# A change to a kernel

A Trainium2 kernel in Tile for eight cores. Each change is traced through the code before it is run; then its result is given, and at the end why.

## The inputs

From the reference program:

~~~python
kernel_name = 'mk_adaln_ffn_d1_seqx_r8_59e4d1'
~~~

The reference program's inputs, by name, type and shape, before any split over the cores:

~~~text
x: bfloat16 [16, 128, 256]
cond_2048: bfloat16 [16, 256]
L0_cond_ada_w: bfloat16 [256, 1536]
L0_cond_ada_b: bfloat16 [1536]
L0_cond_qkv_w: bfloat16 [256, 6144]
L0_cond_qkv_b: bfloat16 [6144]
L0_cond_out_w: bfloat16 [2048, 256]
L0_cond_out_b: bfloat16 [256]
L0_cond_ffn_w1: bfloat16 [256, 1024]
L0_cond_ffn_b1: bfloat16 [1024]
L0_cond_ffn_w2: bfloat16 [1024, 256]
L0_cond_ffn_b2: bfloat16 [256]
L0_ffn_attn_norm_w: bfloat16 [256]
L0_ffn_q_w: bfloat16 [2048, 256]
L0_ffn_k_w: bfloat16 [512, 256]
L0_ffn_v_w: bfloat16 [512, 256]
L0_ffn_o_w: bfloat16 [256, 2048]
L0_ffn_q_norm_w: bfloat16 [128]
L0_ffn_k_norm_w: bfloat16 [128]
L0_ffn_ffn_norm_w: bfloat16 [256]
L0_ffn_gate_w: bfloat16 [8, 256]
L0_ffn_wg: bfloat16 [8, 176, 256]
L0_ffn_wu: bfloat16 [8, 176, 256]
L0_ffn_wd: bfloat16 [8, 256, 176]
~~~

## The kernel

This version passes the check below. Parts that the changes do not touch are left out, as marked.

~~~python
import heapq
import numpy as np
from contextlib import ExitStack
import concourse.bass as bass
from concourse import mybir
BF = mybir.dt.bfloat16
H = mybir.dt.float16
F32 = mybir.dt.float32
ACT = mybir.ActivationFunctionType
ALU = mybir.AluOpType
AX = mybir.AxisListType
CORES = ("core_a", "core_b", "hbm")
EPS = 1e-6
NEG = -1e30
def input_shard_spec():
    return {"x": (CORES, None, None), "cond_2048": (CORES, None)}
def tables():
    t = np.arange(128, dtype=np.float64)
    f = 1.0 / (1000000.0 ** (np.arange(0, 128, 2, dtype=np.float64) / 128))
    ang = np.outer(t, f)
    c, s = np.cos(ang), np.sin(ang)
    cos = np.concatenate([c, c], 1)
# ... lines 23 to 30 left out
    def __init__(self, name, tag=None, tile=None, ready=0.0, keep=0):
        self.name, self.tag, self.tile, self.ready = name, tag, tile, ready
        self.writers, self.readers = [], []
        self.slot = None
        self.keep = keep
class Step:
    def __init__(self, idx, alts, r, w, bias, table):
        self.idx, self.alts, self.r, self.w, self.bias, self.table = idx, alts, r, w, bias, table
        self.deps, self.succ = set(), set()
        self.label = ""
class Sched:
    LAT = 200.0
    def __init__(self):
        self.steps, self.tags, self.label = [], {}, ""
    def tag(self, name, slots):
        self.tags[name] = slots
    def step(self, alts, r=(), w=(), rw=(), bias=0.0, table=None):
        s = Step(len(self.steps), alts, list(r) + list(rw), list(w) + list(rw), bias, table)
        s.label = self.label
        for v in s.r:
            s.deps.update(v.writers)
        self.steps.append(s)
        for v in s.w:
            v.writers.append(s.idx)
        for v in s.r:
            if v not in rw:
                v.readers.append(s.idx)
        return s
    TICK = 8192 / 2.4
    FILL = 0.6
    PHASE = 1620.0
    def pe_run(self, t, cols):
        t += self.PHASE
        k = int(t // self.TICK)
        while True:
            while len(self.ticks) <= k:
                full = self.ticks[-1][0] >= 3060
                self.ticks.append([0.0, (self.ticks[-1][1] + 1) if full else 0])
            st = self.ticks[k][1]
            rate = 1.2 if st == 0 else (2.4 if st == 1 else 1.95)
            left = max((k + 1) * self.TICK - t, 0.0)
            if cols <= left * rate:
                self.ticks[k][0] += cols
                t += cols / rate
                break
            self.ticks[k][0] += left * rate
            cols -= left * rate
            k += 1
            t = k * self.TICK
        return t - self.PHASE
    def run(self):
        self.ticks = [[0.0, 0]]
        self.pe_run(650.0, 5 * 512.0)
        n = len(self.steps)
        for s in self.steps:
            for d in s.deps:
                self.steps[d].succ.add(s.idx)
        prio = [0.0] * n
        for s in reversed(self.steps):
            c = min(a[1] for a in s.alts)
            prio[s.idx] = c + max([prio[j] + self.LAT for j in s.succ], default=s.bias)
        for s in self.steps:
            if s.label[:1] in ("f", "m") or len(s.label) == 3 and s.label[:2] == "a2":
                prio[s.idx] += self.BONUS
        labels = sorted({s.label for s in self.steps})
        which = np.array([labels.index(s.label) for s in self.steps])
        for seed, amp, share, grouped in self.PERT:
            rs = np.random.RandomState(seed)
            m = len(labels) if grouped else n
            d = amp * rs.standard_normal(m) * (rs.random_sample(m) < share)
            prio = list(np.array(prio) + (d[which] if grouped else d))
        left = [len(s.deps) for s in self.steps]
        end, eng_of = [None] * n, [None] * n
        free = {}
        slots = {t: [[0.0, sl] for sl in sl_list] for t, sl_list in self.tags.items()}
        nread = {}
        ready = {s.idx for s in self.steps if left[s.idx] == 0}
        order = []
        tableset = ['exp']
        while ready:
            cand = {}
            for i in sorted(ready):
# ... lines 113 to 123 left out
                for a in s.alts:
                    e, cost = a[0], a[1]
                    t = max(base, free.get(e, 0.0))
                    for d in s.deps:
                        t = max(t, end[d] + (self.LAT if eng_of[d] != e else 60.0))
# ... lines 129 to 133 left out
            for e, lst in cand.items():
                t0 = min(c[0] for c in lst) + self.WIN
                c = max((c for c in lst if c[0] <= t0), key=lambda c: (prio[c[2]] - c[0] * 0.001 - c[4] * self.TPEN, -c[2]))
                if best is None or c[1] < best[1]:
                    best = c
# ... lines 139 to 153 left out
            if e == "P":
# ... lines 155 to 158 left out
                if nf and ok:
# ... lines 160 to 164 left out
                    t = max(t, fe)
                end[i] = self.pe_run(t, cost * 2.4)
            else:
                end[i] = t + cost + pen
            eng_of[i] = e
            free[e] = end[i]
            ready.discard(i)
            order.append((t, len(order), i, fn))
# ... lines 173 to 191 left out
        self.busy = {}
        for s in self.steps:
            a = [x for x in s.alts if x[0] == eng_of[s.idx]][0]
            self.busy[eng_of[s.idx]] = self.busy.get(eng_of[s.idx], 0) + a[1]
        return [(i, fn) for _, _, i, fn in order]
    WIN = 100.0
    PERT = ((45573, 50.0, 0.1, 1), (78632, 50.0, 0.3, 1), (12330, 100.0, 0.02, 0), (28638, 1500.0, 0.02, 0), (25967, 100.0, 0.1, 0), (71672, 200.0, 0.3, 0), (57722, 400.0, 0.1, 1))
    BONUS = 0.0
    TPEN = 1.0
    AW = 1.0
def kernel(tc, ins, outs):
    nc = tc.nc
    V, S, T, G, SP = nc.vector, nc.scalar, nc.tensor, nc.gpsimd, nc.sync
    I = ins
    tab_np, sel_np = tables()
    tab_d = nc.inline_tensor(tab_np, name="ropetab")
    sel_d = nc.inline_tensor(sel_np.astype(np.float16), name="selexp")
    INV = float(128 ** -0.5)
    sc = Sched()
    es = ExitStack()
    with es:
        W = es.enter_context(tc.sbuf_pool(name="w", bufs=1))
        A = es.enter_context(tc.sbuf_pool(name="a", bufs=1))
        PS = es.enter_context(tc.psum_pool(name="ps", bufs=1))
        es.enter_context(tc.manual_schedule())
        rows = lambda name: I[name][:].rearrange("(a p) -> a p", p=128)
        x = A.tile([128, 2, 256], BF, name="x")
        SP.dma_start(out=x[:], in_=I["x"].rearrange("b t d -> t b d"))
        s1 = A.tile([16, 128], BF, name="s1")
        S.dma_start(out=s1[0:4, :], in_=I["cond_2048"][:, :].rearrange("b (k p) -> (b k) p", p=128))
        G.dma_start(out=s1[4:16, :], in_=rows("L0_cond_ada_b"))
        ada_w = I["L0_cond_ada_w"][:, :].rearrange("(k p) c -> p k c", p=128)
        adaw0 = W.tile([128, 2, 512], BF, name="adaw0")
        SP.dma_start(out=adaw0[:], in_=ada_w[:, :, 0:512])
        s2 = A.tile([48, 128], BF, name="s2")
        s3 = A.tile([21, 128], BF, name="s3")
        S.dma_start(out=s2[0:48, :], in_=rows("L0_cond_qkv_b"))
        qkv_w = I["L0_cond_qkv_w"][:, :].rearrange("(k p) c -> p k c", p=128)
        wq, wk, wv = [], [], []
        for g in range(4):
            for lst, off, nm in ((wq, 0, "q"), (wk, 2048, "k"), (wv, 4096, "v")):
                t = W.tile([128, 2, 512], BF, name=f"w{nm}{g}")
# ... lines 234 to 239 left out
        warm = A.tile([128, 1], F32, name="warm")
        warm2 = A.tile([128, 1], F32, name="warm2")
        nhalf = A.tile([128, 32], F32, name="nhalf")
        zt = A.tile([128, 128], BF, name="zt")
        V.memset(zt[:], 0.0)
        V.memset(nhalf[:], -0.5)
        rowb = A.tile([128, 2048], BF, name="rowb")
        V.memset(rowb[:], 0.0)
        ones1 = A.tile([128, 128], BF, name="ones1")
        V.memset(ones1[:], 1.0)
        S.activation(out=warm[:], in_=nhalf[:, 0:1], func=ACT.Exp)
        identb = A.tile([128, 128], BF, name="identb")
# ... lines 252 to 254 left out
        mask = A.tile([128, 4, 128], BF, name="mask")
        ident = A.tile([128, 128], H, name="ident")
        V.tensor_copy(out=ident[:], in_=identb[:])
        perm = A.tile([128, 128], H, name="perm")
        V.tensor_copy(out=perm[:, 0:64], in_=identb[:, 64:128])
        V.tensor_copy(out=perm[:, 64:128], in_=identb[:, 0:64])
        sel = A.tile([128, 128], H, name="sel")
        G.memset(sel[:], 0.0)
        cTs = [A.tile([128, 128], H, name=f"cT{b}") for b in range(2)]
        for b in range(2):
            G.memset(cTs[b][:], 0.0)
        def filler(tl, k):
            for _ in range(k):
                T.matmul(out=tl[:].rearrange("p (a c) -> p a c", a=4), lhsT=zt[:], rhs=zt[:].unsqueeze(1).to_broadcast([128, 4, 128]), start=True, stop=True)
        sc.filler = filler
        onesh = A.tile([128, 128], H, name="onesh")
        G.memset(onesh[:], 1.0)
        onesc = onesh[:, 0:1]
        outw = W.tile([128, 16, 256], BF, name="outw")
# ... lines 274 to 277 left out
        adaw1 = W.tile([128, 2, 1024], BF, name="adaw1")
        SP.dma_start(out=adaw1[:], in_=ada_w[:, :, 512:1536])
        w1 = W.tile([128, 2, 1024], BF, name="w1")
        SP.dma_start(out=w1[:], in_=I["L0_cond_ffn_w1"][:, :].rearrange("(k p) c -> p k c", p=128))
        w2 = W.tile([128, 8, 256], BF, name="w2")
        SP.dma_start(out=w2[:], in_=I["L0_cond_ffn_w2"][:, :].rearrange("(j p) c -> p j c", p=128))
        tab = A.tile([128, 4, 128], F32, name="tab")
        SP.dma_start(out=tab[:], in_=tab_d[:, :].rearrange("t (a b) -> t a b", a=4))
        SP.dma_start(out=sel[0:8, :], in_=sel_d[:, :])
        knw = A.tile([128, 128], BF, name="knw")
        SP.dma_start(out=knw[:], in_=I["L0_ffn_k_norm_w"][:].unsqueeze(0).to_broadcast([128, 128]))
        qwT = W.tile([128, 2, 2048], BF, name="qwT")
        kwT = W.tile([128, 2, 512], BF, name="kwT")
        vwT = W.tile([128, 2, 512], BF, name="vwT")
        owT = W.tile([128, 16, 256], BF, name="owT")
        wgT = W.tile([128, 2, 1408], BF, name="wgT")
        wuT = W.tile([128, 2, 1408], BF, name="wuT")
        wd = W.tile([128, 2, 8, 176], BF, name="wd")
        wdT = W.tile([128, 2, 11, 128], BF, name="wdT")
# ... lines 297 to 304 left out
        wdc = W.tile([128, 2, 11, 128], BF, name="wdc")
        chunk_of = lambda w, k, j: w[:, k, :].rearrange("p (a j) -> p j a", j=11)[:, j]
        US = 1000.0
        wval = lambda nm, t: Val(nm, ready=t * US)
        X = wval("x", 2.6)
# ... lines 310 to 312 left out
        WQ = [wval("wq", 4.8), wval("wq", 8.2), wval("wq", 10.6), wval("wq", 13.0)]
        WK = [wval("wk", 5.9), wval("wk", 9.0), wval("wk", 11.4), wval("wk", 13.8)]
        WV = [wval("wv", 7.0), wval("wv", 9.8), wval("wv", 12.2), wval("wv", 14.6)]
        OUTW = wval("outw", 17.8)
        ROWB = wval("rowb", 18.0)
# ... lines 318 to 320 left out
        TAB = wval("tab", 23.6)
        KW, VW, QW, OW = wval("kw", 24.5), wval("vw", 25.4), wval("qw", 29.0), wval("ow", 32.8)
        WDL, WG, WU = wval("wdl", 38.0), wval("wg", 39.8), wval("wu", 42.6)
        WDC, WD = [Val(f"wdc{k}") for k in range(2)], Val("wd")
        banks = {}
        def psum_tag(name, n):
            sc.tag(name, [PS.tile([128, 512], F32, name=f"{name}{i}") for i in range(n)])
        psum_tag("mp", 5)
        psum_tag("s", 2)
        accb = PS.tile([128, 256], F32, name="accb")
        sc.tag("acc", [accb[:]])
        def pview(v, n=4, dt=F32):
            ap = v.tile[:]
            if dt is H:
                ap = ap.bitcast(H)[:, 0:512]
            return ap.rearrange("p (a c) -> p a c", a=n)
        def sb_tag(name, n, shape, dt):
            sc.tag(name, [A.tile(shape, dt, name=f"{name}_{i}") for i in range(n)])
# ... lines 339 to 346 left out
        def sb(shape, dt, nm):
            cnt[0] += 1
            return Val(nm, tile=A.tile(shape, dt, name=f"{nm}_{cnt[0]}"))
        def mmv():
            return Val("mm", tag="mp", keep=1)
        def step1(e, cost, fn, **kw):
            return sc.step([(e, cost, fn)], **kw)
        def copy_step(dst, src, r, w, n=512, **kw):
            sc.step([("A", 51 + 0.833 * n, lambda: S.copy(out=dst(), in_=src())),
                     ("V", 70 + 1.04 * n, lambda: V.tensor_copy(out=dst(), in_=src()))], r=r, w=w, **kw)
# ... lines 357 to 360 left out
        def f():
            T.transpose(out=cp1.tile[:].bitcast(BF)[:, 0:16], in_=s1[:], identity=identb[0:16, 0:16])
        step1("P", 60, f, r=[S1], w=[cp1])
        def f():
            p = cp1.tile[:].bitcast(BF)
            V.tensor_copy(out=colb1.tile[:], in_=p[:, 0:4])
            V.tensor_copy(out=col1.tile[:], in_=p[:, 0:16])
# ... lines 368 to 372 left out
        col3 = sb([128, 5], F32, "col3")
        qbv = sb([128, 16], F32, "qb")
        gcol = sb([128, 16], BF, "gcol")
        def f():
            T.transpose(out=cp2.tile[:].bitcast(BF)[:, 0:48], in_=s2[:], identity=identb[0:48, 0:48])
        step1("P", 60, f, r=[S2], w=[cp2])
        def f():
            p = cp2.tile[:].bitcast(BF)
            V.tensor_scalar(out=qbv.tile[:], in0=p[:, 0:16], scalar1=INV, scalar2=None, op0=ALU.mult)
            V.tensor_copy(out=col.tile[:], in_=p[:, 0:48])
        step1("V", 210, f, r=[cp2], w=[col, qbv])
        def f():
            T.transpose(out=cp3.tile[:].bitcast(BF)[:, 0:21], in_=s3[:], identity=identb[0:21, 0:21])
        step1("P", 60, f, r=[S3], w=[cp3], bias=-5000.0)
        def f():
            p = cp3.tile[:].bitcast(BF)
            V.tensor_copy(out=col3.tile[:], in_=p[:, 0:5])
            V.tensor_copy(out=gcol.tile[:], in_=p[:, 5:21])
        step1("V", 150, f, r=[cp3], w=[col3, gcol])
        MASK = Val("mask")
        def f():
            G.memset(mask[:], 0.0)
            G.affine_select(out=mask[:], in_=mask[:], compare_op=ALU.is_ge, fill=NEG, base=0, pattern=[[0, 4], [-1, 128]], channel_multiplier=1)
        step1("G", 1060, f, r=[S3], w=[MASK])
        c_an, c_fn, c_qn = col3.tile[:, 0:2], col3.tile[:, 2:4], col3.tile[:, 4:5]
        gateT = gcol.tile[:].rearrange("p (e k) -> p e k", e=8)
        qb = qbv.tile
        def adaw(k, c0, n):
            return adaw0[:, k, c0:c0 + n] if c0 < 512 else adaw1[:, k, c0 - 512:c0 - 512 + n]
        def ada_cols(c0, wv_, name):
            p = Val(name + "p", tag="mp")
            m = sb([128, 4, 2], F32, name)
            def f():
                pv = p.tile[:, 0:8].rearrange("p (a c) -> p a c", a=4)
                for j in range(4):
                    for k in range(2):
                        T.matmul(out=pv[:, j, :], lhsT=adaw(k, (c0 + j) * 128, 128), rhs=condT[:, :, k], start=(k == 0), stop=(k == 1))
            step1("P", 8 * 30, f, r=[colb1, wv_], w=[p])
            def f():
                pv = p.tile[:, 0:8].rearrange("p (a c) -> p a c", a=4)
                V.tensor_tensor(out=m.tile[:], in0=pv, in1=c_adab[:, c0:c0 + 4].unsqueeze(2).to_broadcast([128, 4, 2]), op=ALU.add)
                V.tensor_scalar(out=m.tile[:, 2:4, :], in0=m.tile[:, 2:4, :], scalar1=1.0, scalar2=None, op0=ALU.add)
            step1("V", 220, f, r=[p, col1], w=[m])
            return m
        mod1 = ada_cols(0, ADA0, "mod1")
        def pow_step(out, in_, n, eps, r, w, **kw):
            def f():
                if eps is None:
                    G.tensor_tensor(out=out, in0=in_, in1=nhalf[:, 0:n], op=ALU.pow)
                else:
                    G.tensor_scalar(out=out, in0=in_, scalar1=eps, scalar2=None, op0=ALU.add)
                    G.tensor_tensor(out=out, in0=out, in1=nhalf[:, 0:n], op=ALU.pow)
            step1("G", 310 + 195 * n if n == 1 else 1000, f, r=r, w=w, **kw)
        def tr_pair(xn, bias):
            p = Val("xp", tag="mp")
            def f():
                pv = p.tile[:].bitcast(H)[:, 0:256].rearrange("p (k t) -> p k t", k=2)
                for k in range(2):
                    T.transpose(out=pv[:, k, :], in_=xn.tile[:, k * 128:(k + 1) * 128], identity=ident[:])
            step1("P", 110, f, r=[xn], w=[p], bias=bias)
            return p
        def ln_T(src, srcv, mod, b, name, bias):
            st = sb([128, 6], F32, "bnst")
            mv = sb([128, 2], F32, "mv")
            rs = sb([128, 1], F32, "rs")
            def f():
                V.bn_stats(out=st.tile[:], in_=src)
                V.bn_aggr(out=mv.tile[:], in_=st.tile[:])
                V.tensor_scalar(out=rs.tile[:], in0=mv.tile[:, 1:2], scalar1=EPS, scalar2=None, op0=ALU.add)
            step1("V", 485, f, r=[srcv], w=[mv], bias=bias)
            pow_step(rs.tile[:], rs.tile[:], 1, None, [mv], [rs], bias=bias)
            xn = Val("xn", tag="xn")
            step1("V", 276, lambda: V.tensor_scalar(out=xn.tile[:], in0=src, scalar1=mv.tile[:, 0:1], scalar2=rs.tile[:], op0=ALU.subtract, op1=ALU.mult),
                  r=[srcv, mv, rs], w=[xn], bias=bias)
            p = tr_pair(xn, bias)
            dst = sb([128, 2, 128], H, f"{name}{b}")
            pv = lambda k: p.tile[:].bitcast(H)[:, k * 128:(k + 1) * 128]
            step1("V", 200, lambda: V.tensor_scalar(out=dst.tile[:, 0, :], in0=pv(0), scalar1=mod.tile[:, 2, b:b + 1], scalar2=mod.tile[:, 0, b:b + 1], op0=ALU.mult, op1=ALU.add),
                  r=[p, mod], w=[dst], bias=bias)
            step1("A", 344, lambda: S.activation(out=dst.tile[:, 1, :], in_=pv(1), func=ACT.Identity, scale=mod.tile[:, 3, b:b + 1], bias=mod.tile[:, 1, b:b + 1]),
                  r=[p, mod], w=[dst], bias=bias)
            return dst
        def rms_T(src, wcol, name, bias):
            ms = sb([128, 1], F32, "ms")
            junk = Val("junk", tag="junk")
            rs = sb([128, 1], F32, "rs")
            step1("V", 345, lambda: V.tensor_tensor_reduce(out=junk.tile[:], in0=src.tile[:], in1=src.tile[:], scale=1.0 / 256, scalar=EPS, op0=ALU.mult, op1=ALU.add, accum_out=ms.tile[:]),
                  r=[src], w=[ms, junk], bias=bias)
            pow_step(rs.tile[:], ms.tile[:], 1, None, [ms], [rs], bias=bias)
            xn = Val("xn", tag="xn")
            step1("V", 276, lambda: V.tensor_scalar(out=xn.tile[:], in0=src.tile[:], scalar1=rs.tile[:], scalar2=None, op0=ALU.mult), r=[src, rs], w=[xn], bias=bias)
            p = tr_pair(xn, bias)
            dst = sb([128, 2, 128], H, name)
            pv = lambda k: p.tile[:].bitcast(H)[:, k * 128:(k + 1) * 128]
            step1("V", 200, lambda: V.tensor_scalar(out=dst.tile[:, 0, :], in0=pv(0), scalar1=wcol[:, 0:1], scalar2=None, op0=ALU.mult), r=[p, col3], w=[dst], bias=bias)
            step1("A", 251, lambda: S.activation(out=dst.tile[:, 1, :], in_=pv(1), func=ACT.Identity, scale=wcol[:, 1:2]), r=[p, col3], w=[dst], bias=bias)
            return dst
        def softmax_T(sp, scale, nb, rlist, bias):
            pr = Val("pr", tag="pr")
            sm = sb([128, 4], F32, "sm")
            rc = sb([128, 4], F32, "rc")
            def f():
                sv = pview(sp)
                for u in range(4):
                    S.activation(out=pr.tile[:, u, :], in_=sv[:, u, :], func=ACT.Exp, bias=nb.tile[:, u:u + 1],
                                 scale=(1.0 if scale is None else scale.tile[:, u:u + 1]), accum_out=sm.tile[:, u:u + 1])
            step1("A", 4 * (344 if scale is None else 437), f, r=[sp, nb] + rlist, w=[pr, sm], bias=bias, table="exp")
            step1("V", 95, lambda: V.reciprocal(out=rc.tile[:], in_=sm.tile[:]), r=[sm], w=[rc], bias=bias)
            dg = Val("dg", tag="dg")
            step1("G", 600, lambda: G.affine_select(out=dg.tile[:], in_=rc.tile[:].unsqueeze(2).to_broadcast([128, 4, 128]), compare_op=ALU.is_equal, fill=0.0,
                                                   base=0, pattern=[[0, 4], [-1, 128]], channel_multiplier=1), r=[rc], w=[dg], bias=bias)
            pt = Val("pt", tag="mp")
            def f():
                ptv = pview(pt)
                for u in range(4):
                    T.matmul(out=ptv[:, u, :], lhsT=pr.tile[:, u, :], rhs=dg.tile[:, u, :], start=True, stop=True)
            step1("P", 4 * 54, f, r=[pr, dg], w=[pt], bias=bias)
            pT = Val("pT", tag="pT")
            copy_step(lambda: pT.tile[:], lambda: pview(pt), [pt], [pT], bias=bias)
            return pT
        def attn1(b, xt, bias):
            acc = Val("acc1", tag="acc")
            for g in range(4):
                def attn1_group(g=g):
                    sc.label = f"a1{b}{g}"
                    qp, kp, vp = mmv(), mmv(), mmv()
                    def proj(p, w):
                        def f():
                            pv = pview(p)
                            for i in range(4):
                                for k in range(2):
                                    T.matmul(out=pv[:, i, :], lhsT=w[:, k, i * 128:(i + 1) * 128], rhs=xt.tile[:, k, :], start=(k == 0), stop=(k == 1))
                        return f
                    step1("P", 8 * 54, proj(qp, wq[g]), r=[xt, WQ[g]], w=[qp], bias=bias)
                    qT = Val("qT", tag="qT")
                    def qact():
                        for i in range(4):
                            S.activation(out=qT.tile[:, i, :], in_=pview(qp)[:, i, :], func=ACT.Identity, scale=INV, bias=qb[:, 4 * g + i:4 * g + i + 1])
                    sc.step([("V", 602, lambda: V.scalar_tensor_tensor(out=qT.tile[:], in0=pview(qp), scalar=INV, in1=qb[:, 4 * g:4 * g + 4].unsqueeze(2).to_broadcast([128, 4, 128]), op0=ALU.mult, op1=ALU.add)),
                             ("A", 1004, qact)], r=[qp, qbv], w=[qT], bias=bias)
# ... lines 513 to 515 left out
                    def f():
                        for k in range(2):
                            T.matmul(out=vp.tile[:], lhsT=xt.tile[:, k, :], rhs=wv[g][:, k, :], start=(k == 0), stop=(k == 1))
# ... lines 519 to 522 left out
                    def f():
                        sv = pview(sp)
                        for i in range(4):
                            T.matmul(out=sv[:, i, :], lhsT=qT.tile[:, i, :], rhs=kT.tile[:, i, :], start=True, stop=True)
                    step1("P", 4 * 54, f, r=[qT, kT], w=[sp], bias=bias)
                    nm = sb([128, 4], F32, "nm")
                    step1("V", 600, lambda: V.tensor_reduce(out=nm.tile[:], in_=pview(sp), axis=AX.X, op=ALU.max, negate=True), r=[sp], w=[nm], bias=bias)
                    pT = softmax_T(sp, None, nm, [], bias)
                    op = Val("op", tag="mp")
                    def f():
                        ov = pview(op)
                        for i in range(4):
                            T.matmul(out=ov[:, i, :], lhsT=vs.tile[:, i, :], rhs=pT.tile[:, i, :], start=True, stop=True)
                    step1("P", 4 * 54, f, r=[vs, pT], w=[op], bias=bias)
                    OT = Val("OT", tag=f"OT{b}")
                    bv = col.tile[:, 32 + 4 * g:36 + 4 * g]
                    def oact():
                        for i in range(4):
                            S.activation(out=OT.tile[:, i, :], in_=pview(op)[:, i, :], func=ACT.Identity, bias=bv[:, i:i + 1])
                    sc.step([("V", 602, lambda: V.tensor_tensor(out=OT.tile[:], in0=pview(op), in1=bv.unsqueeze(2).to_broadcast([128, 4, 128]), op=ALU.add)),
                             ("A", 1004, oact)], r=[op, col], w=[OT], bias=bias)
                    def f():
                        if g == 0:
                            T.matmul(out=acc.tile, lhsT=ones1[:], rhs=rowb[:, 0:256], start=True, stop=False)
                        for i in range(4):
                            T.matmul(out=acc.tile, lhsT=OT.tile[:, i, :], rhs=outw[:, 4 * g + i, :], start=False, stop=(g == 3 and i == 3))
# ... lines 549 to 551 left out
        def ffn(b, acc, bias):
            sc.label = f"f{b}"
            xr = sb([128, 256], F32, f"xr{b}")
            def f():
                t = xr.tile
                V.tensor_tensor(out=t[:], in0=acc.tile, in1=gates.tile[:, 0, b, :], op=ALU.mult)
                V.tensor_tensor(out=t[:], in0=t[:], in1=x[:, b, :], op=ALU.add)
# ... lines 559 to 565 left out
                def half(j4=j4):
                    hp = hps[j4]
                    def f():
                        hv = pview(hp)
                        for i in range(4):
                            j = 4 * j4 + i
                            T.matmul(out=hv[:, i, :], lhsT=rowb[:, 1024 + j * 128:1152 + j * 128], rhs=ones1[:], start=True, stop=False)
                            for k in range(2):
                                T.matmul(out=hv[:, i, :], lhsT=w1[:, k, j * 128:(j + 1) * 128], rhs=x2T.tile[:, k, :], start=False, stop=(k == 1))
                    step1("P", 12 * 54, f, r=[x2T, W1, ROWB], w=[hp], bias=bias)
                half()
            for hp, hT in zip(hps, hTs):
                step1("A", 478, lambda hp=hp, hT=hT: S.activation(out=hT.tile[:], in_=pview(hp), func=ACT.Gelu), r=[hp, gw], w=[hT], bias=bias, table="gelu")
            allh.extend(hTs)
            for j4 in range(2):
                def f(j4=j4):
                    if j4 == 0:
                        T.matmul(out=acc.tile, lhsT=ones1[:], rhs=rowb[:, 256:512], start=True, stop=False)
                    for j in range(4):
                        T.matmul(out=acc.tile, lhsT=hTs[j4].tile[:, j, :], rhs=w2[:, 4 * j4 + j, :], start=False, stop=(j4 == 1 and j == 3))
                step1("P", 4 * 107, f, r=[hTs[j4], W2], rw=[acc], bias=bias)
            hid = sb([128, 256], F32, f"hid{b}")
            def f():
                t = hid.tile
                V.tensor_tensor(out=t[:], in0=acc.tile, in1=gates.tile[:, 1, b, :], op=ALU.mult)
                V.tensor_tensor(out=t[:], in0=t[:], in1=xr.tile[:], op=ALU.add)
            step1("V", 700, f, r=[acc, gates, xr], w=[hid], bias=bias)
            return hid
        def attn2(b, hid, bias):
            sc.label = f"a2{b}"
            hc = Val("hc", tag="xn")
            step1("V", 200, lambda: V.tensor_copy(out=hc.tile[:], in_=hid.tile[:]), r=[hid], w=[hc], bias=bias)
            p = tr_pair(hc, bias)
            ht = sb([128, 2, 128], H, f"ht{b}")
            pv_ = lambda k: p.tile[:].bitcast(H)[:, k * 128:(k + 1) * 128]
            step1("V", 200, lambda: V.tensor_scalar(out=ht.tile[:, 0, :], in0=pv_(0), scalar1=c_an[:, 0:1], scalar2=None, op0=ALU.mult), r=[p, col3], w=[ht], bias=bias)
            step1("A", 251, lambda: S.activation(out=ht.tile[:, 1, :], in_=pv_(1), func=ACT.Identity, scale=c_an[:, 1:2]), r=[p, col3], w=[ht], bias=bias)
            ms = sb([128, 1], F32, "ms")
            e2 = sb([128, 2], F32, "e2")
            rs = sb([128, 1], F32, "rs")
            junk = Val("junk", tag="junk")
            def f():
                V.tensor_tensor_reduce(out=junk.tile[:], in0=hid.tile[:], in1=hid.tile[:], scale=1.0 / 256, scalar=EPS, op0=ALU.mult, op1=ALU.add, accum_out=ms.tile[:])
                V.tensor_scalar(out=e2.tile[:, 0:1], in0=ms.tile[:], scalar1=EPS, scalar2=None, op0=ALU.mult)
                V.tensor_scalar(out=e2.tile[:, 1:2], in0=ms.tile[:], scalar1=128 * EPS, scalar2=None, op0=ALU.mult)
            step1("V", 480, f, r=[hid], w=[ms, e2, junk], bias=bias)
            pow_step(rs.tile[:], ms.tile[:], 1, None, [ms], [rs], bias=bias)
            kp = mmv()
            def f():
                for k in range(2):
                    T.matmul(out=kp.tile[:], lhsT=ht.tile[:, k, :], rhs=kwT[:, k, :], start=(k == 0), stop=(k == 1))
            step1("P", 2 * 214, f, r=[ht, KW], w=[kp], bias=bias)
            kr = Val("kr", tag="kr")
            copy_step(lambda: kr.tile[:], lambda: pview(kp), [kp], [kr], bias=bias)
            sq = Val("sq", tag="f32")
            ss = sb([128, 4], F32, "ssk")
            rk = sb([128, 4], F32, "rk")
            rkf = sb([128, 4], F32, "rkf")
            kc = Val("kc", tag="kn")
            ksn = Val("ksn", tag="kn")
            def f():
                for a in range(4):
                    S.activation(out=sq.tile[:, a, :], in_=pview(kp)[:, a, :], func=ACT.Square, scale=128 ** -0.5, accum_out=ss.tile[:, a:a + 1])
            step1("A", 1004, f, r=[kp], w=[sq, ss], bias=bias)
            step1("V", 75, lambda: V.tensor_scalar(out=rkf.tile[:], in0=ss.tile[:], scalar1=e2.tile[:, 0:1], scalar2=None, op0=ALU.add), r=[ss, e2], w=[rkf], bias=bias)
            def f():
                G.tensor_tensor(out=rk.tile[:], in0=rkf.tile[:], in1=nhalf[:, 0:4], op=ALU.pow)
            step1("G", 1050, f, r=[rkf], w=[rk], bias=bias)
            dk = Val("dk", tag="dg")
            step1("G", 600, lambda: G.affine_select(out=dk.tile[:], in_=rk.tile[:].unsqueeze(2).to_broadcast([128, 4, 128]), compare_op=ALU.is_equal, fill=0.0,
                                                   base=0, pattern=[[0, 4], [-1, 128]], channel_multiplier=1), r=[rk], w=[dk], bias=bias)
            step1("V", 340, lambda: V.tensor_tensor(out=kc.tile[:], in0=kr.tile[:], in1=cosk[:].unsqueeze(1).to_broadcast([128, 4, 128]), op=ALU.mult), r=[kr, rope], w=[kc], bias=bias)
            def f():
                for hf in range(2):
                    V.tensor_tensor(out=ksn.tile[:, :, hf * 64:(hf + 1) * 64], in0=kr.tile[:, :, (1 - hf) * 64:(2 - hf) * 64],
                                    in1=sink[:, hf, :].unsqueeze(1).to_broadcast([128, 4, 64]), op=ALU.mult)
            step1("V", 410, f, r=[kr, rope], w=[ksn], bias=bias)
            kT2 = sb([128, 4, 128], H, f"kT2{b}")
            kR2 = sb([128, 4, 128], H, f"kR2{b}")
            pt = Val("pt", tag="mp")
            def f():
                for a in range(4):
                    T.matmul(out=pview(pt)[:, a, :], lhsT=kc.tile[:, a, :], rhs=dk.tile[:, a, :], start=True, stop=False)
                    T.matmul(out=pview(pt)[:, a, :], lhsT=ksn.tile[:, a, :], rhs=dk.tile[:, a, :], start=False, stop=True)
            step1("P", 8 * 54, f, r=[kc, ksn, dk], w=[pt], bias=bias)
            copy_step(lambda: kT2.tile[:], lambda: pview(pt), [pt], [kT2], bias=bias)
            pr = Val("prr", tag="mp")
            step1("P", 214, lambda: T.matmul(out=pview(pr), lhsT=perm[:], rhs=kT2.tile[:], start=True, stop=True), r=[kT2], w=[pr], bias=bias)
            copy_step(lambda: kR2.tile[:], lambda: pview(pr), [pr], [kR2], bias=bias)
            vp = mmv()
            def f():
                for k in range(2):
                    T.matmul(out=vp.tile[:], lhsT=ht.tile[:, k, :], rhs=vwT[:, k, :], start=(k == 0), stop=(k == 1))
            step1("P", 2 * 214, f, r=[ht, VW], w=[vp], bias=bias - 2000.0)
            v2 = sb([128, 512], H, f"v2{b}")
            sc.step([("A", 571, lambda: S.activation(out=v2.tile[:], in_=vp.tile[:], func=ACT.Identity, scale=rs.tile[:])),
                     ("V", 602, lambda: V.tensor_scalar(out=v2.tile[:], in0=vp.tile[:], scalar1=rs.tile[:], scalar2=None, op0=ALU.mult))], r=[vp, rs], w=[v2], bias=bias)
            acc = Val("acc3", tag="acc")
            csb = csq[:].unsqueeze(2).to_broadcast([128, 2, 4, 128])
            for g in range(4):
                def group(g=g):
                    sc.label = f"a2{b}{g}"
                    qp = mmv()
                    def f():
                        pv = pview(qp)
                        for i in range(4):
                            for k in range(2):
                                T.matmul(out=pv[:, i, :], lhsT=qwT[:, k, (4 * g + i) * 128:(4 * g + i + 1) * 128], rhs=ht.tile[:, k, :], start=(k == 0), stop=(k == 1))
# ... lines 674 to 678 left out
                    sc.step([("A", 520, lambda: S.activation(out=sq.tile[:], in_=qr.tile[:], func=ACT.Square)),
                             ("G", 1110, mul(G)), ("V", 336, mul(V))], r=[qr], w=[sq], bias=bias)
                    qcs = Val("qcs", tag="qcs")
                    step1("V", 620, lambda: V.tensor_tensor(out=qcs.tile[:], in0=qr.tile[:].unsqueeze(1).to_broadcast([128, 2, 4, 128]), in1=csb, op=ALU.mult), r=[qr, rope], w=[qcs], bias=bias)
                    ssp = Val("ssp", tag="mp")
                    def f():
                        for u in range(4):
                            T.matmul(out=ssp.tile[:, u:u + 1], lhsT=sq.tile[:, u, :], rhs=onesc, start=True, stop=True)
                    step1("P", 4 * 30, f, r=[sq], w=[ssp], bias=bias)
                    ss = sb([128, 4], F32, "ssq")
                    step1("V", 80, lambda: V.tensor_scalar(out=ss.tile[:], in0=ssp.tile[:, 0:4], scalar1=e2.tile[:, 1:2], scalar2=None, op0=ALU.add), r=[ssp, e2], w=[ss], bias=bias)
# ... lines 690 to 692 left out
                    def f():
                        sv = pview(sp)
                        T.matmul(out=sv, lhsT=identb[:], rhs=mask[:], start=True, stop=False)
                        for i in range(4):
                            T.matmul(out=sv[:, i, :], lhsT=qcs.tile[:, 0, i, :], rhs=kT2.tile[:, g, :], start=False, stop=False)
                        for i in range(4):
                            T.matmul(out=sv[:, i, :], lhsT=qcs.tile[:, 1, i, :], rhs=kR2.tile[:, g, :], start=False, stop=(i == 3))
# ... lines 700 to 702 left out
                    step1("V", 600, lambda: V.tensor_reduce(out=nm.tile[:], in_=pview(sp), axis=AX.X, op=ALU.max, negate=True), r=[sp], w=[nm], bias=bias)
                    step1("V", 80, lambda: V.tensor_tensor(out=nb.tile[:], in0=nm.tile[:], in1=rq.tile[:], op=ALU.mult), r=[nm, rq], w=[nb], bias=bias)
                    pT = softmax_T(sp, rq, nb, [rq], bias)
                    op = Val("op", tag="mp")
                    step1("P", 214, lambda: T.matmul(out=pview(op), lhsT=v2.tile[:, g * 128:(g + 1) * 128], rhs=pT.tile[:], start=True, stop=True), r=[v2, pT], w=[op], bias=bias)
                    OT = Val("OT", tag=f"OT{b}")
                    copy_step(lambda: OT.tile[:], lambda: pview(op), [op], [OT], bias=bias)
                    def f():
                        for i in range(4):
                            T.matmul(out=acc.tile, lhsT=OT.tile[:, i, :], rhs=owT[:, 4 * g + i, :], start=(g == 0 and i == 0), stop=(g == 3 and i == 3))
# ... lines 713 to 715 left out
        def moe(b, hid, acc, bias):
            sc.label = f"m{b}"
            hid2 = sb([128, 256], F32, f"hid2{b}")
            step1("V", 340, lambda: V.tensor_tensor(out=hid2.tile[:], in0=acc.tile, in1=hid.tile[:], op=ALU.add), r=[acc, hid], w=[hid2], bias=bias)
# ... lines 720 to 723 left out
            def f():
                for k in range(2):
                    T.matmul(out=lp.tile[:, 0:8], lhsT=h2T.tile[:, k, :], rhs=gateT[:, :, k], start=(k == 0), stop=(k == 1))
# ... lines 727 to 736 left out
            step1("V", 80, lambda: V.tensor_reduce(out=mx.tile[:], in_=lp.tile[:, 0:8], axis=AX.X, op=ALU.max, negate=True), r=[lp], w=[mx], bias=bias)
            step1("A", 240, lambda: S.activation(out=pe.tile[:], in_=lp.tile[:, 0:8], func=ACT.Exp, bias=mx.tile[:], accum_out=z.tile[:]), r=[lp, mx], w=[pe, z], bias=bias, table="exp")
            def f():
                V.reciprocal(out=rz.tile[:], in_=z.tile[:])
                V.tensor_scalar(out=pp.tile[:], in0=pe.tile[:], scalar1=rz.tile[:], scalar2=None, op0=ALU.mult)
                V.max(out=top.tile[:], in_=pp.tile[:])
                V.tensor_scalar(out=den.tile[:], in0=top.tile[:, 0:1], scalar1=top.tile[:, 1:2], scalar2=1e-9, op0=ALU.add, op1=ALU.add)
                V.reciprocal(out=den.tile[:], in_=den.tile[:])
                V.scalar_tensor_tensor(out=cw.tile[:], in0=pp.tile[:], scalar=top.tile[:, 1:2], in1=pp.tile[:], op0=ALU.is_ge, op1=ALU.mult)
                V.tensor_scalar(out=cb.tile[:], in0=cw.tile[:], scalar1=den.tile[:], scalar2=0.5, op0=ALU.mult, op1=ALU.mult)
# ... lines 747 to 749 left out
            step1("P", 60, lambda: T.transpose(out=cp.tile[:].bitcast(H)[0:8, 0:128], in_=cb.tile[:], identity=ident[:]), r=[cb], w=[cp], bias=bias)
            step1("V", 180, lambda: V.tensor_copy(out=cT.tile[0:8, :], in_=cp.tile[:].bitcast(H)[0:8, 0:128]), r=[cp], w=[cT], bias=bias)
            cbp = Val("cbp", tag="mp")
            cbc = sb([128, 128], H, "cbc")
            step1("P", 54, lambda: T.matmul(out=cbp.tile[:, 0:128], lhsT=sel[:], rhs=cT.tile[:], start=True, stop=True), r=[cT], w=[cbp], bias=bias)
            step1("A", 158, lambda: S.copy(out=cbc.tile[:], in_=cbp.tile[:, 0:128]), r=[cbp], w=[cbc], bias=bias)
            acc = Val("acc4", tag="acc")
            for j0, n in ((0, 4), (4, 4), (8, 3)):
                def chunk(j0=j0, n=n):
                    sc.label = f"m{b}{j0}"
                    gp, up = mmv(), mmv()
                    for (p, w, wv_) in ((gp, wgT, WG), (up, wuT, WU)):
                        def f(p=p, w=w):
                            for i in range(n):
                                for k in range(2):
                                    T.matmul(out=pview(p)[:, i, :], lhsT=chunk_of(w, k, j0 + i), rhs=h2T.tile[:, k, :], start=(k == 0), stop=(k == 1))
                        step1("P", 2 * n * 54, f, r=[h2T, wv_], w=[p], bias=bias)
                    th = Val("th", tag="f32")
                    step1("A", 51 + 107 * n, lambda: S.activation(out=th.tile[:, 0:n], in_=pview(gp)[:, 0:n], func=ACT.Tanh, scale=0.5), r=[gp], w=[th], bias=bias, table="exp")
                    sg = Val("sg", tag="sg")
                    step1("V", 70 + 133 * n, lambda: V.scalar_tensor_tensor(out=sg.tile[:, 0:n], in0=th.tile[:, 0:n], scalar=1.0, in1=pview(gp)[:, 0:n], op0=ALU.add, op1=ALU.mult), r=[gp, th], w=[sg], bias=bias)
                    uc = Val("uc", tag="cbc")
                    step1("A", 51 + 107 * n, lambda: S.copy(out=uc.tile[:, 0:n], in_=pview(up)[:, 0:n]), r=[up], w=[uc], bias=bias)
                    su = Val("su", tag="su")
                    step1("V", 60 + 68 * n, lambda: V.tensor_tensor(out=su.tile[:, 0:n], in0=uc.tile[:, 0:n], in1=sg.tile[:, 0:n], op=ALU.mult), r=[uc, sg], w=[su], bias=bias)
                    aT = Val("aT", tag="aT")
                    mula = lambda e: (lambda: e.tensor_tensor(out=aT.tile[:, 0:n], in0=su.tile[:, 0:n], in1=cbc.tile[:].unsqueeze(1).to_broadcast([128, n, 128]), op=ALU.mult))
                    sc.step([("V", 50 + 70 * n, mula(V)), ("G", 80 + 230 * n, mula(G))], r=[cbc, su], w=[aT], bias=bias)
                    def f():
                        for i in range(n):
                            j = j0 + i
                            T.matmul(out=acc.tile.rearrange("p (k d) -> p k d", k=2), lhsT=aT.tile[:, i, :], rhs=wdT[:, :, j, :], start=(j == 0), stop=(j == 10))
                    step1("P", n * 107, f, r=[aT, WD], rw=[acc], bias=bias)
                chunk()
            step1("V", 340, lambda: V.tensor_tensor(out=fin[:, b, :], in0=acc.tile, in1=hx.tile[:], op=ALU.add), r=[acc, hx], w=[FIN[b]], bias=bias)
        LEAD = 4000.0
        bs = [LEAD, 0.0]
        x1T = [ln_T(x[:, b, :], X, mod1, b, "x1T", bs[b]) for b in range(2)]
        gates = sb([128, 2, 2, 256], F32, "gates")
        for gi, c0 in ((0, 4), (1, 10)):
            def gate(gi=gi, c0=c0):
                gp = Val("gp", tag="mp")
                gc = sb([128, 2, 2], F32, f"gc{gi}")
                gd = Val("gd", tag="gd")
                def f():
                    pv = gp.tile[:, 0:4].rearrange("p (b j) -> p b j", b=2)
                    for j in range(2):
                        for k in range(2):
                            T.matmul(out=pv[:, :, j], lhsT=adaw(k, (c0 + j) * 128, 128), rhs=condT[:, :, k], start=(k == 0), stop=(k == 1))
                step1("P", 120, f, r=[colb1, ADA1], w=[gp])
                step1("V", 75, lambda: V.tensor_tensor(out=gc.tile[:], in0=gp.tile[:, 0:4].rearrange("p (b j) -> p b j", b=2),
                                                       in1=c_adab[:, c0:c0 + 2].unsqueeze(1).to_broadcast([128, 2, 2]), op=ALU.add), r=[gp, col1], w=[gc])
                step1("G", 600, lambda: G.affine_select(out=gd.tile[:], in_=gc.tile[:].rearrange("p b j -> p (b j)").unsqueeze(2).to_broadcast([128, 4, 128]), compare_op=ALU.is_equal, fill=0.0,
                                                       base=0, pattern=[[0, 4], [-1, 128]], channel_multiplier=1), r=[gc], w=[gd])
                gb = Val("gb", tag="mp")
                step1("P", 214, lambda: T.matmul(out=pview(gb), lhsT=onesh[:], rhs=gd.tile[:], start=True, stop=True), r=[gd], w=[gb])
                copy_step(lambda: gates.tile[:, gi], lambda: pview(gb, 2), [gb], [gates])
# ... lines 807 to 809 left out
        cosk = A.tile([128, 128], H, name="cosk")
        sink = A.tile([128, 2, 64], H, name="sink")
        csq = A.tile([128, 2, 128], H, name="csq")
        def f():
            G.tensor_tensor(out=cosk[:], in0=tab[:, 0, :], in1=knw[:], op=ALU.mult)
            G.tensor_tensor(out=sink[:, 0, :], in0=tab[:, 1, 0:64], in1=knw[:, 64:128], op=ALU.mult)
            G.tensor_tensor(out=sink[:, 1, :], in0=tab[:, 1, 64:128], in1=knw[:, 0:64], op=ALU.mult)
            G.tensor_scalar(out=csq[:], in0=tab[:, 2:4, :], scalar1=c_qn, scalar2=None, op0=ALU.mult)
        step1("G", 1900, f, r=[TAB, col3], w=[rope])
        fin = A.tile([128, 2, 256], BF, name="fin")
        FIN = [Val(f"fin{b}") for b in range(2)]
        for k in range(2):
            def reorder(k=k):
                sc.label = "w"
                rv = lambda: wd[:, k].rearrange("d e i -> d (e i)").rearrange("d (a j) -> d j a", j=11)
                sc.step([("V", 1500, lambda: V.tensor_copy(out=wdc[:, k], in_=rv())), ("A", 1300, lambda: S.copy(out=wdc[:, k], in_=rv())),
                         ("G", 2900, lambda: G.tensor_copy(out=wdc[:, k], in_=rv()))], r=[WDL], w=[WDC[k]])
                step1("D", 4000, lambda: SP.dma_start_transpose(out=wdT[:, k], in_=wdc[:, k].rearrange("d j a -> d (j a)")), r=[WDC[k], WG, WU], w=[WD])
# ... lines 828 to 835 left out
        def gather(b):
            every = A.tile([128, 8, 256], BF, name=f"every{b}")
            with tc.collective(replica_groups=[list(range(8))], shared_outs=[every[:]], sems=1) as cc:
                (recv,) = cc.sems
                cc.remote_dma_broadcast_einops(every[:], fin[:, b, :], remote_sem=recv, repeat="R p f -> S p R f")
                cc.wait_inc(recv, 16, acquire=[every[:]])
            outv = outs[0].rearrange("(r b) t d -> b t r d", b=2)[b]
            for h in range(2):
                (SP if h == 0 or b == 0 else S).dma_start(out=outv[:, 4 * h:4 * h + 4, :], in_=every[:, 4 * h:4 * h + 4, :])
# ... lines 845 to 850 left out
~~~

## The check

Each version is built for the chip and then run in the instruction-level simulator with its race detector on. The run must end, and the outputs must be finite and agree with the reference within bounds. A version can fail by a data race, a semaphore race, a deadlock, NaN or inf, wrong values, a read of memory that it has not written, or a refusal by the build. The simulator fills memory that was never written with NaN and refuses most reads of bytes that still belong to an earlier tile. Tile gives a tile its slot at its first write; tiles of one tag take their slots in the order in which the code first writes them, while other ready work may be reordered; a deadlock over slots is found when the kernel is built. The race detector takes semaphore waits and drains, with what follows from them, as order. Queue order serves between TensorE's matmuls and transposes, except in the row-tile case below; on another engine it does not order a compute instruction's write after an earlier compute instruction's read, whatever the distance. It also counts as data races, when nothing orders them, two engines on one PSUM bank and 32-partition quadrant, reads included; two matmuls from different row tiles of one tiling mode into one bank and quadrant; and two Pool instructions in which different Q7 cores both read or both write the same 16 partitions, the cores being counted from each operand's start partition. A wait on an engine's compute instruction covers its earlier compute instructions. Most reads of SBUF or PSUM bytes last written under another tensor's name are refused, padding included.

## Change 1, to the kernel above

~~~diff
--- before.py
+++ after.py
@@ -80,7 +80,7 @@
         return t - self.PHASE
     def run(self):
         self.ticks = [[0.0, 0]]
-        self.pe_run(650.0, 5 * 512.0)
+        self.warm_end = self.pe_run(650.0, 5 * 512.0)
         n = len(self.steps)
         for s in self.steps:
             for d in s.deps:
@@ -101,7 +101,7 @@
             prio = list(np.array(prio) + (d[which] if grouped else d))
         left = [len(s.deps) for s in self.steps]
         end, eng_of = [None] * n, [None] * n
-        free = {}
+        free = {"P": self.warm_end}
         slots = {t: [[0.0, sl] for sl in sl_list] for t, sl_list in self.tags.items()}
         nread = {}
         ready = {s.idx for s in self.steps if left[s.idx] == 0}
@@ -195,9 +195,9 @@
             self.busy[eng_of[s.idx]] = self.busy.get(eng_of[s.idx], 0) + a[1]
         return [(i, fn) for _, _, i, fn in order]
     WIN = 100.0
-    PERT = ((45573, 50.0, 0.1, 1), (78632, 50.0, 0.3, 1), (12330, 100.0, 0.02, 0), (28638, 1500.0, 0.02, 0), (25967, 100.0, 0.1, 0), (71672, 200.0, 0.3, 0), (57722, 400.0, 0.1, 1))
+    PERT = ((51678, 100.0, 0.02, 0), (94418, 100.0, 0.1, 0), (2172, 100.0, 0.3, 1), (85370, 400.0, 0.02, 0), (90050, 800.0, 0.3, 1), (69382, 200.0, 0.1, 0), (51150, 200.0, 0.1, 0), (57512, 800.0, 0.1, 1), (42234, 200.0, 0.3, 0), (16781, 200.0, 1.0, 0), (53078, 100.0, 1.0, 1), (16169, 200.0, 0.3, 1), (87340, 100.0, 0.1, 0), (12076, 100.0, 0.1, 0), (83779, 6000.0, 0.02, 0), (17338, 200.0, 0.1, 0))
     BONUS = 0.0
-    TPEN = 1.0
+    TPEN = 0.0
     AW = 1.0
 def kernel(tc, ins, outs):
     nc = tc.nc
@@ -424,13 +424,10 @@
                     G.tensor_tensor(out=out, in0=out, in1=nhalf[:, 0:n], op=ALU.pow)
             step1("G", 310 + 195 * n if n == 1 else 1000, f, r=r, w=w, **kw)
         def tr_pair(xn, bias):
-            p = Val("xp", tag="mp")
-            def f():
-                pv = p.tile[:].bitcast(H)[:, 0:256].rearrange("p (k t) -> p k t", k=2)
-                for k in range(2):
-                    T.transpose(out=pv[:, k, :], in_=xn.tile[:, k * 128:(k + 1) * 128], identity=ident[:])
-            step1("P", 110, f, r=[xn], w=[p], bias=bias)
-            return p
+            ps = [Val(f"xp{k}", tag="mp") for k in range(2)]
+            for k in range(2):
+                step1("P", 55, lambda k=k: T.transpose(out=ps[k].tile[:].bitcast(H)[:, 0:128], in_=xn.tile[:, k * 128:(k + 1) * 128], identity=ident[:]), r=[xn], w=[ps[k]], bias=bias)
+            return ps
         def ln_T(src, srcv, mod, b, name, bias):
             st = sb([128, 6], F32, "bnst")
             mv = sb([128, 2], F32, "mv")
@@ -446,11 +443,11 @@
                   r=[srcv, mv, rs], w=[xn], bias=bias)
             p = tr_pair(xn, bias)
             dst = sb([128, 2, 128], H, f"{name}{b}")
-            pv = lambda k: p.tile[:].bitcast(H)[:, k * 128:(k + 1) * 128]
+            pv = lambda k: p[k].tile[:].bitcast(H)[:, 0:128]
             step1("V", 200, lambda: V.tensor_scalar(out=dst.tile[:, 0, :], in0=pv(0), scalar1=mod.tile[:, 2, b:b + 1], scalar2=mod.tile[:, 0, b:b + 1], op0=ALU.mult, op1=ALU.add),
-                  r=[p, mod], w=[dst], bias=bias)
+                  r=[p[0], mod], w=[dst], bias=bias)
             step1("A", 344, lambda: S.activation(out=dst.tile[:, 1, :], in_=pv(1), func=ACT.Identity, scale=mod.tile[:, 3, b:b + 1], bias=mod.tile[:, 1, b:b + 1]),
-                  r=[p, mod], w=[dst], bias=bias)
+                  r=[p[1], mod], w=[dst], bias=bias)
             return dst
         def rms_T(src, wcol, name, bias):
             ms = sb([128, 1], F32, "ms")
@@ -463,9 +460,9 @@
             step1("V", 276, lambda: V.tensor_scalar(out=xn.tile[:], in0=src.tile[:], scalar1=rs.tile[:], scalar2=None, op0=ALU.mult), r=[src, rs], w=[xn], bias=bias)
             p = tr_pair(xn, bias)
             dst = sb([128, 2, 128], H, name)
-            pv = lambda k: p.tile[:].bitcast(H)[:, k * 128:(k + 1) * 128]
-            step1("V", 200, lambda: V.tensor_scalar(out=dst.tile[:, 0, :], in0=pv(0), scalar1=wcol[:, 0:1], scalar2=None, op0=ALU.mult), r=[p, col3], w=[dst], bias=bias)
-            step1("A", 251, lambda: S.activation(out=dst.tile[:, 1, :], in_=pv(1), func=ACT.Identity, scale=wcol[:, 1:2]), r=[p, col3], w=[dst], bias=bias)
+            pv = lambda k: p[k].tile[:].bitcast(H)[:, 0:128]
+            step1("V", 200, lambda: V.tensor_scalar(out=dst.tile[:, 0, :], in0=pv(0), scalar1=wcol[:, 0:1], scalar2=None, op0=ALU.mult), r=[p[0], col3], w=[dst], bias=bias)
+            step1("A", 251, lambda: S.activation(out=dst.tile[:, 1, :], in_=pv(1), func=ACT.Identity, scale=wcol[:, 1:2]), r=[p[0], col3], w=[dst], bias=bias)
             return dst
         def softmax_T(sp, scale, nb, rlist, bias):
             pr = Val("pr", tag="pr")
@@ -597,9 +594,9 @@
             step1("V", 200, lambda: V.tensor_copy(out=hc.tile[:], in_=hid.tile[:]), r=[hid], w=[hc], bias=bias)
             p = tr_pair(hc, bias)
             ht = sb([128, 2, 128], H, f"ht{b}")
-            pv_ = lambda k: p.tile[:].bitcast(H)[:, k * 128:(k + 1) * 128]
-            step1("V", 200, lambda: V.tensor_scalar(out=ht.tile[:, 0, :], in0=pv_(0), scalar1=c_an[:, 0:1], scalar2=None, op0=ALU.mult), r=[p, col3], w=[ht], bias=bias)
-            step1("A", 251, lambda: S.activation(out=ht.tile[:, 1, :], in_=pv_(1), func=ACT.Identity, scale=c_an[:, 1:2]), r=[p, col3], w=[ht], bias=bias)
+            pv_ = lambda k: p[k].tile[:].bitcast(H)[:, 0:128]
+            step1("V", 200, lambda: V.tensor_scalar(out=ht.tile[:, 0, :], in0=pv_(0), scalar1=c_an[:, 0:1], scalar2=None, op0=ALU.mult), r=[p[0], col3], w=[ht], bias=bias)
+            step1("A", 251, lambda: S.activation(out=ht.tile[:, 1, :], in_=pv_(1), func=ACT.Identity, scale=c_an[:, 1:2]), r=[p[0], col3], w=[ht], bias=bias)
             ms = sb([128, 1], F32, "ms")
             e2 = sb([128, 2], F32, "e2")
             rs = sb([128, 1], F32, "rs")
@@ -610,11 +607,12 @@
                 V.tensor_scalar(out=e2.tile[:, 1:2], in0=ms.tile[:], scalar1=128 * EPS, scalar2=None, op0=ALU.mult)
             step1("V", 480, f, r=[hid], w=[ms, e2, junk], bias=bias)
             pow_step(rs.tile[:], ms.tile[:], 1, None, [ms], [rs], bias=bias)
-            kp = mmv()
-            def f():
-                for k in range(2):
-                    T.matmul(out=kp.tile[:], lhsT=ht.tile[:, k, :], rhs=kwT[:, k, :], start=(k == 0), stop=(k == 1))
-            step1("P", 2 * 214, f, r=[ht, KW], w=[kp], bias=bias)
+            kp, kp2 = mmv(), mmv()
+            for p_ in (kp, kp2):
+                def f(p_=p_):
+                    for k in range(2):
+                        T.matmul(out=p_.tile[:], lhsT=ht.tile[:, k, :], rhs=kwT[:, k, :], start=(k == 0), stop=(k == 1))
+                step1("P", 2 * 214, f, r=[ht, KW], w=[p_], bias=bias)
             kr = Val("kr", tag="kr")
             copy_step(lambda: kr.tile[:], lambda: pview(kp), [kp], [kr], bias=bias)
             sq = Val("sq", tag="f32")
@@ -625,8 +623,8 @@
             ksn = Val("ksn", tag="kn")
             def f():
                 for a in range(4):
-                    S.activation(out=sq.tile[:, a, :], in_=pview(kp)[:, a, :], func=ACT.Square, scale=128 ** -0.5, accum_out=ss.tile[:, a:a + 1])
-            step1("A", 1004, f, r=[kp], w=[sq, ss], bias=bias)
+                    S.activation(out=sq.tile[:, a, :], in_=pview(kp2)[:, a, :], func=ACT.Square, scale=128 ** -0.5, accum_out=ss.tile[:, a:a + 1])
+            step1("A", 1004, f, r=[kp2], w=[sq, ss], bias=bias)
             step1("V", 75, lambda: V.tensor_scalar(out=rkf.tile[:], in0=ss.tile[:], scalar1=e2.tile[:, 0:1], scalar2=None, op0=ALU.add), r=[ss, e2], w=[rkf], bias=bias)
             def f():
                 G.tensor_tensor(out=rk.tile[:], in0=rkf.tile[:], in1=nhalf[:, 0:4], op=ALU.pow)
@@ -782,7 +780,7 @@
                     step1("P", n * 107, f, r=[aT, WD], rw=[acc], bias=bias)
                 chunk()
             step1("V", 340, lambda: V.tensor_tensor(out=fin[:, b, :], in0=acc.tile, in1=hx.tile[:], op=ALU.add), r=[acc, hx], w=[FIN[b]], bias=bias)
-        LEAD = 4000.0
+        LEAD = 2500.0
         bs = [LEAD, 0.0]
         x1T = [ln_T(x[:, b, :], X, mod1, b, "x1T", bs[b]) for b in range(2)]
         gates = sb([128, 2, 2, 256], F32, "gates")
~~~

### Trace

1. Hunks in order.
 - `run`: keeps the return of the warm-up `pe_run` and seeds `free` with `{"P": self.warm_end}`.
 - `PERT`, `TPEN`: new perturbation seeds, and no table penalty in the choice.
 - `tr_pair`: one `xp` value with two transposes becomes two `mp` values, `xp0` and `xp1`, each with its own step and bank.
 - `ln_T`: `pv(k)` reads `p[k]`; the reader lists become `p[0]` (V) and `p[1]` (A).
 - `rms_T`: `pv(k)` reads `p[k]`; both reader lists become `p[0]`.
 - `attn2` head: same pattern as `rms_T`, through `pv_`.
 - `attn2` key projection: `kp` is computed twice, into `kp` and `kp2`; the Square reads `kp2`.
 - `LEAD`: 4000 to 2500.

2. `free` and `warm_end`. `pe_run` returns `t - self.PHASE`, a float. The only printed read is `free.get(e, 0.0)`, so no modelled TensorE step starts before `warm_end`. This is host arithmetic only; nothing on the chip depends on it.

3. `PERT`, `TPEN`, `LEAD`. Each `PERT` entry still has four fields, matching `for seed, amp, share, grouped in self.PERT`. `TPEN` only scales a penalty in the `max` key, and `LEAD` only feeds `bias`. They alter the emission order, which stays topological over `s.deps`. So correctness rests on every read being listed in `r`.

4. `tr_pair`, shapes. For k=0 and k=1: `ps[k].tile[:].bitcast(H)[:, 0:128]`, 256 bytes per partition at the start of a 2 KiB bank. The input is fp16 `xn` [128,128] and the identity is fp16. The Trainium skill's PSUM page says a 2-byte transpose writes pairs as aligned words; 128 elements at unit step from a 4-byte boundary is the correct case. The lambda binds `k=k`, and `ps` is local to the call. PSUM space stays 5 + 2 + 1 banks. Both transposes are legal.

5. `ln_T`. The V step reads `pv(0)` with `r=[p[0], mod]`; the A step reads `pv(1)` with `r=[p[1], mod]`. In `step`, `s.deps.update(v.writers)` makes A depend on the second transpose, and `v.readers.append(s.idx)` keeps `xp1` alive until A. The two engines now read different banks. This use is complete.

6. `rms_T`. The A line is `S.activation(out=dst.tile[:, 1, :], in_=pv(1), ...), r=[p[0], col3]`. It reads `p[1].tile`, but the list names `p[0]`. Is there another path from the second transpose to A? `dst` is only written by V and A, and `xn` reaches A only through the first transpose. So A has no edge from the `xp1` writer, and `p[1].readers` stays empty. The edge is absent.

7. What an empty reader list does to the slot. The slot bookkeeping is in lines left out of `run`. Printed values that have writers and no readers already exist: `junk` in `rms_T`, and `sq` of the key path in `attn2` (tag `f32`, written by the Square with `w=[sq, ss]`). The slot of `junk` must be handed on with no reader finishing, or repeated uses of that tag would run dry. On that evidence `xp1` is free for the next `mp` writer once its transpose is done.

8. What it does to the priority. `prio[s.idx] = c + max([prio[j] + self.LAT for j in s.succ], default=s.bias)`. The second transpose in `rms_T` has no successors, so its value is 55 + bias: 55 for b=1, 2555 for b=0, before perturbation. The first transpose leads to the rest of its batch and carries the length of that chain. Any other TensorE step able to start within `WIN` = 100 ns generally wins over the second transpose.

9. Does Tile restore the order by itself? The five `mp` tiles are created once in `psum_tag`; the values are names for them. Tile orders accesses to one tile in the order emitted. If A is emitted before the transpose, or after another value has been written into that tile, Tile synchronises exactly that order. So there is no race and no refused read. A simply receives the other value's bytes.

10. By hand, one trip. First transpose ends at time e. A may start from e + 200, and later if ScalarE is busy; a `softmax_T` step holds it 4 × 344 = 1376 ns and a 512-column copy about 478 ns. If TensorE takes the second transpose at e, it ends near e + 55 and the slot is free. In the wait for A, an `mp` writer of the other batch (a projection, `pt` or `op`) can be given that bank. If TensorE takes a 432 ns projection at e instead, A is emitted first and reads the bank's former occupant. Only a short stretch with an idle ScalarE and no competing `mp` writer leaves the right data.

11. `attn2` head. `in_=pv_(1)` again has `r=[p[0], col3]`, the same gap. With `x2T` and `h2T` produced by `rms_T` in partly omitted bodies, and `attn2` printed, the gap recurs for both batches: up to six sites, with attention work of the other batch overlapping some of them. One bad site is enough.

12. What bytes would A read? Most `mp` occupants are fp32 matmul sums: `qp`, `kp`, `vp`, `op`, `gp`, `up`. A reads the first 64 words of the bank as 128 fp16 values per partition. Every second value is the low half of an fp32 mantissa. Fp16 exponent bits all ones occur in about 1 of 32 such halves, so 128 × 64 of them give about 256 NaN or inf. `ACT.Identity` reads these to form `dst`, over which the next matmul contracts. A former occupant with clean low halves (`prr`, `gb`) or an older transpose would give finite wrong numbers instead.

13. `kp` and `kp2`. `def f(p_=p_)` binds the value and `step1` captures it at once. `kp` is written before `kr` reads it through `copy_step` with `[kp]`. `kp2` is read by the Square, whose step has `r=[kp2]`. Each group has `start=(k == 0)` in its own bank, 512 fp32 columns. The readers need no further `mp` slot, so two live values of five drain; whether `keep` adds a condition is in lines left out. `kp2` is correct.

14. Weighing. The projection pair, the scheduler seeds and `ln_T` hold. The fault is the `p[0]` listed where `p[1]` is read, in `rms_T` and `attn2`. It depends on the schedule, whose slot rules are partly unseen, but the low priority and the unread slot push toward it at several sites. The forecast is fp32 bits read as fp16, so NaN or inf, with finite wrong values as the second possibility and a lucky order as the third.

Verdict before the run: it produces NaN or inf (chance of passing: 27 in 100).

### Result

The version produced NaN or inf.

~~~text
concourse.bass_interp.WorkerFailure: Worker process crashed during simulation: 1 (exit code 1), 2 (exit code 1), 3 (exit code 1), 4 (exit code 1), 5 (exit code 1), 6 (exit code 1), 7 (exit code 1), 8 (exit code 1)
Worker 1 raised bass_rust.NonfiniteError: mp1_205 has 235 nan elements, 1.434326171875%
(The other workers' errors are in this exception's `raised`, and on stderr.)
~~~

## Trying a fix

Steps 6 and 11 found this fault, and step 12 the symptom: `mp1_205` is an `mp` bank, and 235 NaN at 1.434326171875% means 16384 = 128 × 128 elements read, one fp16 transpose half. Both ScalarE readers of `p[1].tile` must list `p[1]`.

~~~diff
--- before.py
+++ after.py
@@ -463,5 +463,5 @@
             pv = lambda k: p[k].tile[:].bitcast(H)[:, 0:128]
             step1("V", 200, lambda: V.tensor_scalar(out=dst.tile[:, 0, :], in0=pv(0), scalar1=wcol[:, 0:1], scalar2=None, op0=ALU.mult), r=[p[0], col3], w=[dst], bias=bias)
-            step1("A", 251, lambda: S.activation(out=dst.tile[:, 1, :], in_=pv(1), func=ACT.Identity, scale=wcol[:, 1:2]), r=[p[0], col3], w=[dst], bias=bias)
+            step1("A", 251, lambda: S.activation(out=dst.tile[:, 1, :], in_=pv(1), func=ACT.Identity, scale=wcol[:, 1:2]), r=[p[1], col3], w=[dst], bias=bias)
             return dst
         def softmax_T(sp, scale, nb, rlist, bias):
@@ -597,5 +597,5 @@
             pv_ = lambda k: p[k].tile[:].bitcast(H)[:, 0:128]
             step1("V", 200, lambda: V.tensor_scalar(out=ht.tile[:, 0, :], in0=pv_(0), scalar1=c_an[:, 0:1], scalar2=None, op0=ALU.mult), r=[p[0], col3], w=[ht], bias=bias)
-            step1("A", 251, lambda: S.activation(out=ht.tile[:, 1, :], in_=pv_(1), func=ACT.Identity, scale=c_an[:, 1:2]), r=[p[0], col3], w=[ht], bias=bias)
+            step1("A", 251, lambda: S.activation(out=ht.tile[:, 1, :], in_=pv_(1), func=ACT.Identity, scale=c_an[:, 1:2]), r=[p[1], col3], w=[ht], bias=bias)
             ms = sb([128, 1], F32, "ms")
             e2 = sb([128, 2], F32, "e2")
~~~

Each ScalarE step now follows the second transpose and keeps its bank held until the read has been emitted. The new edges also change priorities and so the whole emission order, and `xp1` holds one of the five `mp` banks for longer. Every printed reader of `xp1` drains without needing a further `mp` bank, so exhaustion is unlikely. What remains is a fault in left-out lines that the NaN hid. A pass is expected. Chance of passing: 90 in 100.

The patched version passed the check.

The run confirms that naming `p[1]` in the two lists clears the NaN, in the simulator; the patched version was not run on a chip. It cures the fault and gives up no part of the change: each step waits only for what it reads. The cause's "Both ScalarE readers" miscounts, since `ln_T` is a third and already lists `p[1]`. That the bank stays held rests on left-out slot lines of `run`. No run tested either line alone.

## Why change 1 failed

The deciding rule is in the code: `s.deps.update(v.writers)` builds edges only from listed values, and `v.readers.append(s.idx)` records only listed readers. Before the change `tr_pair` wrote both halves of one `xp` value in one step, so `r=[p, col3]` covered either half.

On a chip there is harm too: the instructions are emitted in the wrong order, so ScalarE would read the same foreign bytes. That is not run.

The trace in hindsight. Step 6 decided it: A "reads `p[1].tile`, but the list names `p[0]`". Step 12's "about 256" recounts correctly, and the run bears it out.

Step 2 is false in "nothing on the chip depends on it". `free` enters `t = max(base, free.get(e, 0.0))`, and those times help choose the emission order and who gets which bank; it is harmless to correctness only where every read is listed, and here the order decides whether the missing entry shows.

Step 10's last sentence is too strict. With a busy ScalarE the transpose can also be emitted before A, and A then reads the right data if no other value has been written into that bank.

Steps 7 and 10 rest on left-out slot lines of `run`, and step 8's biases on left-out calls. Step 11's "`x2T` and `h2T` produced by `rms_T`" is unsupported: both calls are left out. `s1[4:16]` takes twelve rows of the modulation bias; the printed code uses columns 0 to 3 for `mod1` and 4, 5, 10 and 11 for the gates. That leaves 6 to 9 for a second modulation, so `x2T` more likely comes from `ln_T`, whose lists are right, and the sites would likely be four. The failing run and the pass of the patched version settle that some emitted order gave the read foreign data, but not whether the read came before the transpose or after the bank was reused, nor which of the sites failed.

To carry over. When one tile is split into several scheduler values, match each value that a step's lambda reads against that step's `r=` list, at every call site; a hand-built scheduler knows only what is listed.
